# Q/K scratch hand-off reworked: waits before the scratch is rewritten, scratch writes iterated row-major over a new Q/K feature order

A Trainium2 kernel in raw Bass, reviewed for correctness before it was run.

## The reference

~~~python
import numpy as np
import jax
import jax.numpy as jnp
def _softmax(x, axis=-1):
    return jax.nn.softmax(x, axis=axis)
def _gelu(x):
    return jax.nn.gelu(x, approximate=True)
def _silu(x):
    return jax.nn.silu(x)
def _sigmoid(x):
    return jax.nn.sigmoid(x)
def _layernorm(x, axis=-1, eps=1e-05):
    m = jnp.mean(x, axis=axis, keepdims=True)
    v = jnp.var(x, axis=axis, keepdims=True)
    return (x - m) / jnp.sqrt(v + eps)
def _scatter_add(tgt, idx, src, axis=0):
    return tgt.at[idx].add(src)
def _segment_sum(src, seg, n):
    return jax.ops.segment_sum(src, seg, n)
kernel_name = 'mk_adaln_d1_jaxref_r8_a389e4'
def setup_inputs(seed: int=0):
    np.random.seed(seed)
    _w = jnp.asarray
    def _L0_attn_setup():
        import jax, jax.numpy as jnp
        import numpy as np
        N_HEADS = 16
        WINDOW = 32
        def _sliding_window_bias(seq_len: int) -> jnp.ndarray:
            i = jnp.arange(seq_len)[:, None]
            j = jnp.arange(seq_len)[None, :]
            allowed = jnp.abs(i - j) <= WINDOW
            return jnp.where(allowed, 0.0, -jnp.inf).astype(jnp.float32)
        key = jax.random.key(seed)
        ks = jax.random.split(key, 6)
        B, S, D = (2, 256, 128)
        std = 0.02
        x = jax.random.normal(ks[0], (B, S, D), dtype=jnp.float32)
        wq = jax.random.normal(ks[1], (D, D), dtype=jnp.float32) * std
        wk = jax.random.normal(ks[2], (D, D), dtype=jnp.float32) * std
        wv = jax.random.normal(ks[3], (D, D), dtype=jnp.float32) * std
        wo = jax.random.normal(ks[4], (D, D), dtype=jnp.float32) * std
        bq = jnp.zeros((D,), jnp.float32)
        bk = jnp.zeros((D,), jnp.float32)
        bv = jnp.zeros((D,), jnp.float32)
        bo = jnp.zeros((D,), jnp.float32)
        return {'x': x, 'wq': wq, 'bq': bq, 'wk': wk, 'bk': bk, 'wv': wv, 'bv': bv, 'wo': wo, 'bo': bo}
    _L0_attn_in = _L0_attn_setup()
    def _L0_ffn_setup():
        import jax, jax.numpy as jnp
        import numpy as np
        DIM = 128
        HIDDEN = 128
        NUM_EXPERTS = 8
        TOP_K = 2
        key = jax.random.key(seed)
        ks = jax.random.split(key, 8)
        std = 0.02
        x = jax.random.normal(ks[0], (2, 128, DIM), dtype=jnp.float32)
        gate_w = jax.random.normal(ks[1], (NUM_EXPERTS, DIM), dtype=jnp.float32) * std
        w1 = jax.random.normal(ks[2], (NUM_EXPERTS, DIM, HIDDEN), dtype=jnp.float32) * std
        w2 = jax.random.normal(ks[3], (NUM_EXPERTS, HIDDEN, DIM), dtype=jnp.float32) * std
        w3 = jax.random.normal(ks[4], (NUM_EXPERTS, DIM, HIDDEN), dtype=jnp.float32) * std
        w1s = jax.random.normal(ks[5], (1, DIM, HIDDEN), dtype=jnp.float32) * std
        w2s = jax.random.normal(ks[6], (1, HIDDEN, DIM), dtype=jnp.float32) * std
        w3s = jax.random.normal(ks[7], (1, DIM, HIDDEN), dtype=jnp.float32) * std
        return {'x': x, 'gate_w': gate_w, 'w1': w1, 'w2': w2, 'w3': w3, 'w1s': w1s, 'w2s': w2s, 'w3s': w3s}
    _L0_ffn_in = _L0_ffn_setup()
    _L0_c = _w((lambda *s: np.random.randn(*s).astype(np.float32) * 0.05)(16, 128))
    _L0_wmod = _w((lambda *s: np.random.randn(*s).astype(np.float32) * 0.05)(128, 6 * 128) * 128 ** (-0.5))
    _d = {'L0_attn_x': _L0_attn_in['x'], 'L0_attn_wq': _L0_attn_in['wq'], 'L0_attn_bq': _L0_attn_in['bq'], 'L0_attn_wk': _L0_attn_in['wk'], 'L0_attn_bk': _L0_attn_in['bk'], 'L0_attn_wv': _L0_attn_in['wv'], 'L0_attn_bv': _L0_attn_in['bv'], 'L0_attn_wo': _L0_attn_in['wo'], 'L0_attn_bo': _L0_attn_in['bo'], 'L0_ffn_gate_w': _L0_ffn_in['gate_w'], 'L0_ffn_w1': _L0_ffn_in['w1'], 'L0_ffn_w2': _L0_ffn_in['w2'], 'L0_ffn_w3': _L0_ffn_in['w3'], 'L0_ffn_w1s': _L0_ffn_in['w1s'], 'L0_ffn_w2s': _L0_ffn_in['w2s'], 'L0_ffn_w3s': _L0_ffn_in['w3s'], 'L0_c': _L0_c, 'L0_wmod': _L0_wmod}
    _x0 = _d['L0_attn_x']
    _d['L0_attn_x'] = jax.random.normal(jax.random.fold_in(jax.random.key(seed), 1), (16, 512, 128), dtype=_x0.dtype)
    del _x0
    return _d
def reference(L0_attn_x, L0_attn_wq, L0_attn_bq, L0_attn_wk, L0_attn_bk, L0_attn_wv, L0_attn_bv, L0_attn_wo, L0_attn_bo, L0_ffn_gate_w, L0_ffn_w1, L0_ffn_w2, L0_ffn_w3, L0_ffn_w1s, L0_ffn_w2s, L0_ffn_w3s, L0_c, L0_wmod):
    def _L0_attn_ref(x, wq, bq, wk, bk, wv, bv, wo, bo):
        import jax, jax.numpy as jnp
        import numpy as np
        N_HEADS = 16
        WINDOW = 32
        def _sliding_window_bias(seq_len: int) -> jnp.ndarray:
            i = jnp.arange(seq_len)[:, None]
            j = jnp.arange(seq_len)[None, :]
            allowed = jnp.abs(i - j) <= WINDOW
            return jnp.where(allowed, 0.0, -jnp.inf).astype(jnp.float32)
        B, S, D = x.shape
        H = N_HEADS
        dh = D // H
        scale = dh ** (-0.5)
        q = (x @ wq.T + bq).reshape(B, S, H, dh).transpose(0, 2, 1, 3)
        k = (x @ wk.T + bk).reshape(B, S, H, dh).transpose(0, 2, 1, 3)
        v = (x @ wv.T + bv).reshape(B, S, H, dh).transpose(0, 2, 1, 3)
        scores = jnp.einsum('bhqd,bhkd->bhqk', q, k) * scale
        scores = scores + _sliding_window_bias(S)[None, None]
        attn = jax.nn.softmax(scores, axis=-1)
        out = jnp.einsum('bhqk,bhkd->bhqd', attn, v)
        out = out.transpose(0, 2, 1, 3).reshape(B, S, D)
        return out @ wo.T + bo
    def _L0_ffn_ref(x, gate_w, w1, w2, w3, w1s, w2s, w3s):
        import jax, jax.numpy as jnp
        import numpy as np
        DIM = 128
        HIDDEN = 128
        NUM_EXPERTS = 8
        TOP_K = 2
        bs, slen, dim = x.shape
        xt = x.reshape(bs * slen, dim)
        logits = xt @ gate_w.T
        scores = jax.nn.softmax(logits.astype(jnp.float32), axis=1).astype(x.dtype)
        top_scores, sel = jax.lax.top_k(scores, TOP_K)
        sel_flat = sel.reshape(-1)
        order = jnp.argsort(sel_flat, stable=True)
        top_scores_sorted = top_scores.reshape(-1)[order]
        token_idx = order // TOP_K
        eid = sel_flat[order]
        routed_in = xt[token_idx] * top_scores_sorted[:, None]
        out_routed = jnp.zeros_like(routed_in)
        for e in range(NUM_EXPERTS):
            m = (eid == e)[:, None]
            xe = jnp.where(m, routed_in, 0.0)
            h = jax.nn.silu(xe @ w1[e]) * (xe @ w3[e])
            out_routed = out_routed + jnp.where(m, h @ w2[e], 0.0)
        hs = jax.nn.silu(xt @ w1s[0]) * (xt @ w3s[0])
        out = hs @ w2s[0]
        out = out.at[token_idx].add(out_routed)
        return out.reshape(bs, slen, dim)
    x = L0_attn_x
    mod = (_silu(L0_c) @ L0_wmod).reshape(L0_c.shape[0], 6, 1, -1)
    sa, ca, ga, sb, cb, gb = (mod[:, 0], mod[:, 1], mod[:, 2], mod[:, 3], mod[:, 4], mod[:, 5])
    ga = (2 * (ga >= 0) - 1) * jnp.maximum(jnp.abs(ga), 0.25)
    gb = (2 * (gb >= 0) - 1) * jnp.maximum(jnp.abs(gb), 0.25)
    h = _layernorm(x, axis=-1) * (1 + ca) + sa
    x = x + ga * _L0_attn_ref(h, L0_attn_wq, L0_attn_bq, L0_attn_wk, L0_attn_bk, L0_attn_wv, L0_attn_bv, L0_attn_wo, L0_attn_bo)
    h = _layernorm(x, axis=-1) * (1 + cb) + sb
    x = x + gb * _L0_ffn_ref(h, L0_ffn_gate_w, L0_ffn_w1, L0_ffn_w2, L0_ffn_w3, L0_ffn_w1s, L0_ffn_w2s, L0_ffn_w3s)
    return x
_drawn_inputs = setup_inputs
def setup_inputs(seed=0):
    import zlib
    import numpy as np
    out = dict(_drawn_inputs(seed))
    spreads = {'L0_attn_bq': (0.0, 0.8),
     'L0_attn_bk': (0.0, 0.8),
     'L0_attn_bv': (0.0, 0.8),
     'L0_attn_bo': (0.0, 0.324)}
    factors = {'L0_attn_wq': 8.0,
     'L0_attn_wk': 8.0,
     'L0_attn_wv': 8.0,
     'L0_attn_wo': 8.0,
     'L0_ffn_gate_w': 8.0,
     'L0_ffn_w1': 8.0,
     'L0_ffn_w2': 8.0,
     'L0_ffn_w3': 8.0,
     'L0_ffn_w1s': 8.0,
     'L0_ffn_w2s': 8.0,
     'L0_ffn_w3s': 8.0}
    for name, (base, spread) in spreads.items():
        noise = np.random.default_rng([zlib.crc32(name.encode()), seed]).standard_normal(out[name].shape)
        drawn = base * np.exp(spread * noise) if base else spread * noise
        out[name] = jnp.asarray(drawn.astype(out[name].dtype))
    for name, factor in factors.items():
        out[name] = (out[name] * factor).astype(out[name].dtype)
    return out
~~~

## The kernel before

This version failed with a data race:

~~~text
RaceCondition: Single-core race (core 0)
WRITE(q_scr) without proper synchronization with prior op READ(q_scr) that updates half_in1 to 128, but this WRITE only waited on half_in1 >= 112. Both are SDMA packets (numbered per (queue, engine) ring, over the whole run, in the order their producers registered them): prior is packets on HWDGE queue of SP (qSPDynamicHW) engines 0,1,2,3,4,5,6,7,8,9,10,11 (#51 on engine 0); current is packets on HWDGE queue of SP (qSPDynamicHW) engines 0,1,2,3 (#58 on engine 0): the two DMAs spray these bytes over their engines differently (or the simulator does not know which engine moves which byte of one o [cut]
Prior Instruction I-126 :  SP DMACopy wait:S[q_scr_w]>=96 out=[dt.float32@q4_set+4096:[[8192, 24], [1024, 4], [1, 256]]] in=[dt.float32@q_scr_set+256:[[512, 96], [1, 1], [1, 256]]] queue=qSPDynamicHW mode=Copy oob_is_err=True cce_op=AluOpType.bypass single_packet=False ant_dge_precooked=False  update:S[half_in1]+=16
Current Instruction I-135 :  SP DMACopy wait:S[q_h]>=3 out=[dt.float32@q_scr_set:[[49152, 4], [512, 32], [1, 512]]] in=[dt.float32@qh_set:[[512, 128], [1, 1], [1, 512]]] queue=qSPDynamicHW mode=Copy oob_is_err=True cce_op=AluOpType.bypass single_packet=False ant_dge_precooked=False  update:S[q_scr_w]+=16
~~~

Parts that the change does not touch are left out, as marked.

~~~python
import numpy as np
import concourse.bass as bass
from concourse import mybir
from contextlib import ExitStack
F32 = mybir.dt.float32
F32R = mybir.dt.float32r
BF16 = mybir.dt.bfloat16
U32 = mybir.dt.uint32
ALU = mybir.AluOpType
ACT = mybir.ActivationFunctionType
AX = mybir.AxisListType
B, S, D = 16, 512, 128
H, DH = 16, 8
HG, HJ = 4, 4
WIN = 32
NE = 8
SCALE = DH ** -0.5
EPS = 1e-5
NEG = -1e30
QB = 128
NQB = S // QB
MB = 32
NMB = S // MB
MK = MB + 2 * WIN
NPAIR = NMB // 2
HS = S // 2
HB = NMB // 2
NX = NE + 1
KROWS = 3 * D // HG
PRING = 4
TRING = 8
ACC = HG * MK
def ln_sems(sem, name):
    return {k: sem(f"{name}_{k}") for k in ("bn", "ve", "rstd", "xn", "tr", "h", "hh", "hl")}
def build(nc, x, w13, w2, wqkv, wo, gate, bias, borow, cT, wmod, out):
    ctx = ExitStack()
    with ctx:
        def sb(name, shape, dt=F32):
            return ctx.enter_context(nc.sbuf_tensor(name, shape, dt))
        def sem(name):
            return ctx.enter_context(nc.semaphore(name))
        q_scr = nc.dram_tensor("q_scr", (HJ, 3, 32, S), F32, kind="Internal").ap()
        k_scr = nc.dram_tensor("k_scr", (HJ, 3, 32, S), F32, kind="Internal").ap()
        m_scr = nc.dram_tensor("m_scr", (B, 2, D), F32, kind="Internal").ap()
        b_scr = nc.dram_tensor("b_scr", (B, D), F32, kind="Internal").ap()
        s_scr = nc.dram_tensor("s_scr", (NQB * NE, QB), F32, kind="Internal").ap()
# ... lines 47 to 62 left out
        ident = sb("ident", [128, 128])
        bmask = sb("bmask", [128, HJ])
        mhalf = sb("mhalf", [128, 1])
        spare = sb("spare", [128, 1])
# ... lines 67 to 74 left out
        hh = sb("hh", [128, S], F32R)
        hl = sb("hl", [128, S], F32R)
        bqs = sb("bqs", [128, 1])
        qh, ql = sb("qh", [128, S], F32R), sb("ql", [128, S], F32R)
        kh, kl = sb("kh", [128, S], F32R), sb("kl", [128, S], F32R)
        vt = sb("vt", [128, NMB, 32])
        vd = sb("vd", [128, NMB, HG, HJ, DH])
        q4 = sb("q4", [128, 2, HG, HJ, HS], F32R)
        k4 = sb("k4", [128, 2, HG, 3, HS], F32R)
        nmx = sb("nmx", [128, NMB, HG])
        acc = sb("acc", [128, NMB, HG])
        rs = sb("rs", [128, NPAIR, 2, HG])
        p = sb("p", [128, PRING, HG, MK])
        pt = sb("pt", [128, TRING, HG, 3, MB])
        o = sb("o", [128, S])
        yt = sb("yt", [128, NQB, D])
        x2 = sb("x2", [128, 2, NQB, D])
        h2h = sb("h2h", [128, 2, S], F32R)
        h2l = sb("h2l", [128, 2, S], F32R)
        rm, dl, ex = sb("rm", [128, NQB]), sb("dl", [128, NQB, NE]), sb("ex", [128, NQB, NE])
        es, er, sc = sb("es", [128, NQB]), sb("er", [128, NQB]), sb("sc", [128, NQB, NE])
        m8 = sb("m8", [128, NQB, 8])
        ix = sb("ix", [128, NQB, 8], U32)
        ixf = sb("ixf", [128, NQB, 2])
        sel = sb("sel", [128, 2, NQB, NE])
        selb = sb("selb", [128, NQB, NE])
        sm = sb("sm", [128, NE, NQB])
        smT = sb("smT", [NQB * NE, QB])
        sbc = sb("sbc", [128, NE, S])
        t, u = sb("t", [128, 2, S]), sb("u", [128, 2, S])
        th = sb("th", [128, 2, S])
        g = sb("g", [128, 2, S])
        start_o = pt[:].rearrange("p s g r q -> p (s g r q)")
        wm = start_o[:, 0:6 * D].rearrange("p (k d) -> p k d", k=6)
        wqf = start_o[:, 6 * D:9 * D].rearrange("p (k d) -> p k d", k=3)
        start_n = p[0:B].rearrange("p k g n -> p (k g n)")
        mraw, mneg, mabs, msgn = (start_n[:, 2 * D * i:2 * D * i + 2 * D].rearrange("p (k d) -> p k d", k=2)
                                  for i in range(4))
        bob, bo2 = start_n[:, 8 * D:9 * D], start_n[:, 9 * D:10 * D]
        land = sbc[:].rearrange("p e s -> p (e s)")
        w13f = land[:, 0:NX * 256].rearrange("p (e k n) -> p e k n", e=NX, k=2)
        w2f = land[:, NX * 256:NX * 384].rearrange("p (e n) -> p e n", e=NX)
        ps_s = ctx.enter_context(nc.psum_tensor("ps_s", [128, 2, 512], F32))
        ps = {n: ctx.enter_context(nc.psum_tensor(f"ps_{n}", [128, 512], F32))
              for n in ("O", "A", "B", "Y", "M0", "M1")}
        w_in = sem("w_in")
        e_in = sem("e_in")
        cst = sem("cst")
        cst_all = sem("cst_all")
        z_in = sem("z_in")
        s_th = sem("s_th")
        s_sv = sem("s_sv")
        s_sl = sem("s_sl")
        s_mod = sem("s_mod")
        s_md = sem("s_md")
        s_bo = sem("s_bo")
        s_mr = sem("s_mr")
        s_mw = sem("s_mw")
        s_ma = sem("s_ma")
        s_wh = sem("s_wh")
        s_wl = sem("s_wl")
        s_w2 = sem("s_w2")
        s_bq = sem("s_bq")
        l1, l2 = ln_sems(sem, "l1"), ln_sems(sem, "l2")
        x_in = sem("x_in")
        b_in = sem("b_in")
        xb_d = sem("xb_d")
        q_mm, k_mm, v_mm = sem("q_mm"), sem("k_mm"), sem("v_mm")
        q_h, k_h = sem("q_h"), sem("k_h")
        q_l, k_l = sem("q_l"), sem("k_l")
        vt_d, vd_d = sem("vt_d"), sem("vd_d")
        q_scr_w, k_scr_w = sem("q_scr_w"), sem("k_scr_w")
        half_in = [sem(f"half_in{h}") for h in range(2)]
        sc_mm = sem("sc_mm")
        mx_d = sem("mx_d")
        exp_d = sem("exp_d")
        rs_d = sem("rs_d")
        nm_d = sem("nm_d")
        tr_d = sem("tr_d")
        pv_mm = sem("pv_mm")
        o_d = sem("o_d")
        wg_d = sem("wg_d")
        wo_mm = sem("wo_mm")
        x2_d = sem("x2_d")
        g_mm = sem("g_mm")
        g_dl, g_ex = sem("g_dl"), sem("g_ex")
        g_ch = sem("g_ch")
        smt_mm, smt_cp = sem("smt_mm"), sem("smt_cp")
        s_wr = sem("s_wr")
        s_in = [sem(f"s_in{k}") for k in range(NE // 2)]
        a_mm, b_mm = sem("a_mm"), sem("b_mm")
        t_d, u_d = sem("t_d"), sem("u_d")
        th_d = sem("th_d")
        w_d = sem("w_d")
        g_d = sem("g_d")
        y_mm = sem("y_mm")
        f_d = sem("f_d")
        fin_d = sem("fin_d")
        out_d = sem("out_d")
        IDENT = 2
        NG = 11
        block = ctx.enter_context(nc.Block())
        def pipeline(eng, body):
            body(0, 0, attn=True, nxt=True, tail=False, old=False, new=False)
            body(1, 1, attn=True, nxt=True, tail=True, old=False, new=True)
            with eng.Fori(1, B // 2 - 1) as i:
                body(2 * i, 0)
                body(2 * i + 1, 1)
            body(B - 2, 0)
            body(B - 1, 1, nxt=False)
            body(B, 0, attn=False, nxt=False)
            body(B + 1, 1, attn=False, nxt=False, tail=False, new=False)
        def col(tile, k, b):
            return tile[:, k, bass.ds(b, 1)]
        OLD = ((2, 3), (4,), (5,), (6,), (7,), (8,), (), ())
        NEW = ((), (), (), (), (), (), (0,), (1,))
        @block.sync
        def _(sp):
            sp.dma_start(wqf, wqkv).then_inc(w_in, 16)
            sp.dma_start(ct[:], cT).then_inc(w_in, 16)
            sp.dma_start(wm, wmod).then_inc(w_in, 16)
            sp.dma_start(bia[:], bias).then_inc(w_in, 16)
            sp.dma_start(gw[:], gate).then_inc(w_in, 16)
            sp.dma_start(wom[:], wo).then_inc(w_in, 16)
            sp.dma_start(bob, borow.to_broadcast([B, D])).then_inc(w_in, 16)
            def load_x(b):
                sp.dma_start(xt[:], x[bass.ds(b, 1)].rearrange("o (a p) d -> p (o a) d", p=128)).then_inc(x_in, 16)
            def load_bias(b):
                sp.dma_start(brow[:], b_scr[bass.ds(b, 1)].to_broadcast([128, D])).then_inc(b_in, 16)
            def put_scratch(b):
                sp.wait_ge(q_h, b + 1)
                sp.dma_start(q_scr[:, 0], qh[:].bitcast(F32)).then_inc(q_scr_w, 16)
                sp.dma_start(q_scr[:, 2], qh[:].bitcast(F32)).then_inc(q_scr_w, 16)
                sp.wait_ge(q_l, b + 1)
                sp.dma_start(q_scr[:, 1], ql[:].bitcast(F32)).then_inc(q_scr_w, 16)
                sp.wait_ge(k_h, b + 1)
                sp.dma_start(k_scr[:, 0], kh[:].bitcast(F32)).then_inc(k_scr_w, 16)
                sp.dma_start(k_scr[:, 1], kh[:].bitcast(F32)).then_inc(k_scr_w, 16)
                sp.wait_ge(k_l, b + 1)
                sp.dma_start(k_scr[:, 2], kl[:].bitcast(F32)).then_inc(k_scr_w, 16)
            def load_half(b, h):
                keys = k_scr.rearrange("j c (d g) s -> (j c d) g s", g=HG)
                sp.wait_ge(q_scr_w, 48 * b + 48)
                for j in range(HJ):
                    sp.dma_start(q4[24 * j:24 * j + 24, h, :, j, :].bitcast(F32),
                                 q_scr[j].rearrange("c (d g) s -> (c d) g s", g=HG)[:, :, HS * h:HS * h + HS]
                                 ).then_inc(half_in[h], 16)
                sp.wait_ge(k_scr_w, 48 * b + 48)
                for role in range(3):
                    lo = max(HS * h + MB * (role - 1), 0)
                    hi = min(HS * h + HS + MB * (role - 1), S)
                    at = lo - HS * h - MB * (role - 1)
                    sp.dma_start(k4[0:KROWS, h, :, role, at:at + hi - lo].bitcast(F32),
                                 keys[:, :, lo:hi]).then_inc(half_in[h], 16)
            def spread_scores(b):
                sp.wait_ge(smt_cp, b + 1)
                sp.dma_start(s_scr, smT[:]).then_inc(s_wr, 16)
                sp.wait_ge(s_wr, 16 * b + 16)
                if isinstance(b, int) and b == 0:
                    sp.wait_ge(s_wl, 2)
                    sp.wait_ge(s_w2, 1)
                src = s_scr.rearrange("(o r) n -> o (r n)", o=1)
                for k in range(NE // 2):
                    if not (isinstance(b, int) and b == 0):
                        sp.wait_ge(u_d, NX * (b - 1) + 2 * k + 3)
                    sp.dma_start(sbc[:, 2 * k:2 * k + 2, :].rearrange("p e s -> p (e s)"),
                                 src[:, 2 * k * S:2 * k * S + 2 * S].to_broadcast([128, 2 * S])).then_inc(s_in[k], 16)
            def store(b):
                sp.wait_ge(fin_d, b + 1)
                sp.dma_start(out[bass.ds(b, 1)].rearrange("o (a p) d -> p (o a) d", p=128), yt[:]).then_inc(out_d, 16)
            load_x(0)
            sp.dma_start(w13f, w13).then_inc(e_in, 16)
            sp.dma_start(w2f, w2).then_inc(e_in, 16)
            put_scratch(0)
            sp.wait_ge(z_in, 1)
            sp.wait_ge(cst_all, 1)
            load_half(0, 0)
            load_half(0, 1)
            sp.wait_ge(s_mr, 1)
            sp.dma_start(m_scr, mrow[:, 0:2]).then_inc(s_mw, 16)
            sp.dma_start(b_scr, mrow[:, 2]).then_inc(s_mw, 16)
            sp.wait_ge(s_mw, 32)
            load_bias(0)
            src = m_scr.rearrange("(o b) k d -> o (b k d)", o=1).to_broadcast([128, B * 2 * D])
            sp.dma_start(mall[:].rearrange("p b k d -> p (b k d)"), src).then_inc(s_ma, 16)
            sp.wait_ge(xb_d, 1)
            load_x(1)
            load_bias(1)
            def body(b, par, attn=True, nxt=True, tail=True, old=True, new=True):
                if attn and not (isinstance(b, int) and b == 0):
                    sp.wait_ge(sc_mm, NMB * b)
                    load_half(b, 1)
                if nxt:
                    put_scratch(b + 1)
                    sp.wait_ge(sc_mm, NMB * b + HB)
                    load_half(b + 1, 0)
                    if not (isinstance(b, int) and b == B - 2):
                        sp.wait_ge(xb_d, b + 2)
                        load_x(b + 2)
                        load_bias(b + 2)
                if tail:
                    spread_scores(b - 1)
                if old:
                    store(b - 2)
            pipeline(sp, body)
            sp.wait_ge(out_d, 16 * B + 16)
        @block.gpsimd
        def _(pool):
            made = [0]
            def const(ins):
                made[0] += 1
                ins.then_inc(cst, 1)
                pool.wait_ge(cst, made[0])
            def keep(tile, pattern, base, cm, op=ALU.is_ge, val=NEG):
                const(nc.gpsimd.affine_select(out=tile, in_=tile, compare_op=op, fill=val, base=base,
                                              pattern=pattern, channel_multiplier=cm))
            def inverse(b, s, ln):
                pool.wait_ge(s["ve"], b + 1)
                nc.gpsimd.tensor_tensor(ln["rstd"][:], ln["ve"][:], mhalf[:].to_broadcast([128, NQB]),
                                        ALU.pow).then_inc(s["rstd"], 1)
            def gate_wo(b, first):
                if first:
                    pool.wait_ge(s_ma, 16)
                    pool.wait_ge(w_in, 112)
                else:
                    pool.wait_ge(wo_mm, b)
                nc.gpsimd.tensor_tensor(womg[:], wom[:], mall[:, bass.ds(b, 1), 0, :].rearrange("p o d -> p (o d)"),
                                        ALU.mult).then_inc(wg_d, 1)
            def add_bias(b, par, wait_x2):
                pool.wait_ge(x_in, 16 * b + 16)
                pool.wait_ge(b_in, 16 * b + 16)
                if wait_x2:
                    pool.wait_ge(x2_d, b - 1)
                nc.gpsimd.tensor_tensor(xb[:, par], xt[:], brow[:].unsqueeze(1).to_broadcast([128, NQB, D]),
                                        ALU.add).then_inc(xb_d, 1)
            def low_h1(b):
                pool.wait_ge(l1["hh"], b + 1)
                nc.gpsimd.tensor_tensor(hl[:], ln1["h"][:], hh[:].bitcast(F32), ALU.subtract).then_inc(l1["hl"], 1)
            def low_h2(b, par):
                pool.wait_ge(l2["hh"], b + 1)
                nc.gpsimd.tensor_tensor(h2l[:, par], ln2["h"][:], h2h[:, par].bitcast(F32),
                                        ALU.subtract).then_inc(l2["hl"], 1)
            def norm(b, n):
                pool.wait_ge(rs_d, NPAIR * b + n // 2 + 1)
                nc.gpsimd.tensor_tensor(p[:, n % PRING], p[:, n % PRING],
                                        rs[:, n // 2, n % 2, :].unsqueeze(2).to_broadcast([128, HG, MK]),
                                        ALU.mult).then_inc(nm_d, 1)
            def expand_v(b, h, first):
                pool.wait_ge(vt_d, b + 1)
                if not first:
                    pool.wait_ge(pv_mm, NMB * (b - 1) + HB * h + HB)
                rows = HB * HG
                nc.gpsimd.tensor_tensor(
                    vd[:, HB * h:HB * h + HB].rearrange("p k g j d -> p (k g) j d"),
                    vt[:, HB * h:HB * h + HB].rearrange("p k (g d) -> p (k g) d", g=HG).unsqueeze(2)
                    .to_broadcast([128, rows, HJ, DH]),
                    bmask[:].unsqueeze(1).unsqueeze(3).to_broadcast([128, rows, HJ, DH]),
                    ALU.mult).then_inc(vd_d, 1)
            def finish(b, par):
                pool.wait_ge(f_d, b + 1)
                nc.gpsimd.tensor_tensor(yt[:], yt[:], x2[:, par], ALU.add).then_inc(fin_d, 1)
            def expert(b, n, par):
                pool.wait_ge(u_d, NX * b + n + 1)
                nc.gpsimd.tensor_tensor(u[:, par], t[:, par], u[:, par], ALU.mult).then_inc(w_d, 1)
            nc.gpsimd.memset(mhalf[:], -0.5).then_inc(out_d, 16)
            const(nc.gpsimd.memset(ident[:], 0.0))
            keep(ident[:], [[-1, 128]], 0, 1, ALU.not_equal, 1.0)
            assert made[0] == IDENT
            inverse(0, l1, ln1)
            const(nc.gpsimd.memset(bmask[:], 1.0))
            keep(bmask[:], [[-32, HJ]], 0, 1, val=0.0)
            keep(bmask[:], [[32, HJ]], 31, -1, val=0.0)
            const(nc.gpsimd.iota(iota8[:], [[1, NE]], base=0, channel_multiplier=0,
                                 allow_small_or_imprecise_dtypes=True))
# ... lines 349 to 354 left out
            for h in range(2):
                keep(edge[:, h, :, 0], [[0, HG], [0, HB], [1, MB]], 0, -1)
                keep(edge[:, h, :, 2], [[0, HG], [0, HB], [-1, MB]], 0, 1)
            const(nc.gpsimd.memset(edge[:, 0, :, 0, 0].bitcast(F32), NEG))
            const(nc.gpsimd.memset(edge[:, 1, :, 2, HB - 1].bitcast(F32), NEG))
            nc.gpsimd.tensor_copy(q4[KROWS:128].rearrange("p h g j (q n) -> p (h g j) q n", q=MB),
                                  ident[KROWS:128, KROWS:128].unsqueeze(1).unsqueeze(3)
                                  .to_broadcast([MB, 2 * HG * HJ, MB, HB])).then_inc(cst_all, 1)
            pool.wait_ge(cst_all, 1)
            gate_wo(0, True)
            add_bias(0, 0, False)
            def body(b, par, attn=True, nxt=True, tail=True, old=True, new=True):
# ... lines 367 to 373 left out
                for s in range(NPAIR):
# ... lines 375 to 381 left out
                    if s == 0 and nxt:
                        inverse(b + 1, l1, ln1)
                    if s == 1 and attn and not (isinstance(b, int) and b == 0):
                        expand_v(b, 1, False)
                    if s == 2:
# ... lines 387 to 404 left out
        def _(act):
# ... lines 406 to 417 left out
            def high_h1(b, first):
                act.wait_ge(l1["h"], b + 1)
                if not first:
                    act.wait_ge(v_mm, b)
                nc.scalar.activation(hh[:], ln1["h"][:], ACT.Copy).then_inc(l1["hh"], 1)
            def high_q(b, first):
# ... lines 424 to 426 left out
                else:
                    act.wait_ge(q_scr_w, 48 * b)
                nc.scalar.activation(qh[:], ps["M1"][:], ACT.Identity, bias=bqs[:]).then_inc(q_h, 1)
            def high_k(b, first):
                act.wait_ge(k_mm, b + 1)
                if not first:
                    act.wait_ge(k_scr_w, 48 * b)
                nc.scalar.activation(kh[:], ps["M0"][:], ACT.Identity, bias=bia[:, 1:2]).then_inc(k_h, 1)
            def probabilities(b, n, first):
                act.wait_ge(mx_d, NMB * b + n + 1)
                if n >= PRING or not first:
                    act.wait_ge(tr_d, NMB * b + n - PRING + 1)
                for gg in range(HG):
                    last = nc.scalar.activation(p[:, n % PRING, gg, :], ps_s[:, n % 2, MK * gg:MK * gg + MK], ACT.Exp,
                                                bias=nmx[:, n, gg:gg + 1],
                                                accum_out=acc[:, n, gg:gg + 1])
                last.then_inc(exp_d, 1)
            def copy_o(b, first):
                act.wait_ge(pv_mm, NMB * b + NMB)
                if not first:
                    act.wait_ge(wo_mm, b)
                nc.scalar.activation(o[:], ps["O"][:], ACT.Copy).then_inc(o_d, 1)
# ... lines 449 to 456 left out
            def router_scores(b, first):
                act.wait_ge(smt_mm, b + 1)
                if not first:
                    act.wait_ge(s_wr, 16 * b)
                nc.scalar.activation(smT[:], ps["M1"][0:NQB * NE, 0:QB], ACT.Copy).then_inc(smt_cp, 1)
            def expert(b, n, par, first):
                if n == 0:
                    act.wait_ge(a_mm, NX * b + 1)
                    if not first:
                        act.wait_ge(w_d, NX * b - 1)
                        act.wait_ge(th_d, NX * b - 1)
                    nc.scalar.activation(t[:, par], ps["A"][:], ACT.Copy).then_inc(t_d, 1)
                    act.wait_ge(b_mm, NX * b + 1)
                    if not first:
                        act.wait_ge(g_d, NX * b - 1)
                    nc.scalar.activation(u[:, par], ps["B"][:], ACT.Copy).then_inc(u_d, 1)
                act.wait_ge(t_d, NX * b + n + 1)
                if n >= 2 or not first:
                    act.wait_ge(g_d, NX * b + n - 1)
                nc.scalar.activation(th[:, par], t[:, par], ACT.Tanh, scale=0.5).then_inc(th_d, 1)
# ... lines 477 to 483 left out
            def body(b, par, attn=True, nxt=True, tail=True, old=True, new=True):
                zero = isinstance(b, int) and b == 0
                one = isinstance(b, int) and b == 1
                def experts(s):
                    if old:
                        for n in OLD[s]:
                            expert(b - 2, n, (par + n) % 2, isinstance(b, int) and b == 2)
                    if new:
                        for n in NEW[s]:
# ... lines 493 to 517 left out
        def _(dve):
# ... lines 519 to 545 left out
            def normal(b, s, ln, src, first):
                dve.wait_ge(s["rstd"], b + 1)
                if not first:
                    dve.wait_ge(s["tr"], b)
                for a in range(NQB):
                    nc.vector.tensor_scalar(ln["xn"][:, a], src[:, a], ln["mv"][:, a, 0:1],
                                            ln["rstd"][:, a:a + 1], ALU.subtract, ALU.mult).then_inc(s["xn"], 1)
            def low_q(b, first):
# ... lines 554 to 556 left out
                else:
                    dve.wait_ge(q_scr_w, 48 * b)
                nc.vector.scalar_tensor_tensor(ql[:], ps["M1"][:], bqs[:], qh[:].bitcast(F32),
                                               ALU.add, ALU.subtract).then_inc(q_l, 1)
            def low_k(b, first):
                dve.wait_ge(k_h, b + 1)
                if not first:
                    dve.wait_ge(k_scr_w, 48 * b)
                nc.vector.scalar_tensor_tensor(kl[:], ps["M0"][:], bia[:, 1:2], kh[:].bitcast(F32),
                                               ALU.add, ALU.subtract).then_inc(k_l, 1)
            def turn_v(b, first):
                dve.wait_ge(v_mm, b + 1)
                if not first:
                    dve.wait_ge(vd_d, 2 * b)
                nc.vector.transpose(vt[:].rearrange("p k c -> p (k c)"), ps["M0"][:]).then_inc(vt_d, 1)
            def maximum(b, n):
                dve.wait_ge(sc_mm, NMB * b + n + 1)
                nc.vector.tensor_reduce(nmx[:, n, :], ps_s[:, n % 2, 0:ACC].rearrange("p (g k) -> p g k", g=HG),
                                        AX.X, ALU.max, negate=True).then_inc(mx_d, 1)
            def invert_sums(b, i):
                dve.wait_ge(exp_d, NMB * b + 2 * i + 2)
                nc.vector.reciprocal(rs[:, i], acc[:, 2 * i:2 * i + 2, :]).then_inc(rs_d, 1)
            def turn_p(b, n, first):
                dve.wait_ge(nm_d, NMB * b + n + 1)
                if n >= TRING:
                    dve.wait_ge(pv_mm, NMB * b + n - TRING + 2)
                elif not first:
                    dve.wait_ge(pv_mm, NMB * (b - 1) + min(n + TRING + 2, NMB))
                nc.vector.transpose(pt[:, n % TRING].rearrange("p g r q -> p (g r q)"),
                                    p[:, n % PRING].rearrange("p g k -> p (g k)")).then_inc(tr_d, 1)
            def residual(b, par, first):
                dve.wait_ge(xb_d, b + 1)
                if not first:
                    dve.wait_ge(fin_d, b - 1)
                dve.wait_ge(wo_mm, b + 1)
# ... lines 592 to 639 left out
            def combine(b, n, par, first):
                dve.wait_ge(th_d, NX * b + n + 1)
                dve.wait_ge(w_d, NX * b + n + 1)
                if n >= 2 or not first:
                    dve.wait_ge(y_mm, NX * b + n - 1)
                nc.vector.scalar_tensor_tensor(g[:, par], th[:, par], 1.0, u[:, par],
# ... lines 646 to 675 left out
            def body(b, par, attn=True, nxt=True, tail=True, old=True, new=True):
                zero = isinstance(b, int) and b == 0
                one = isinstance(b, int) and b == 1
                two = isinstance(b, int) and b == 2
                def open_t(s):
                    if old and OLD[s]:
# ... lines 682 to 746 left out
        def _(pe):
# ... lines 748 to 780 left out
            def scores(b, n, first):
                h, nl = n // HB, n % HB
                if nl == 0:
                    pe.wait_ge(half_in[h], 112 * b + 112)
                if n >= 2 or not first:
                    pe.wait_ge(exp_d, NMB * b + n - 1)
                for gg in range(HG):
                    last = mm(ps_s[:, n % 2, MK * gg:MK * gg + MK], heads[:, h, gg, nl:nl + HB * (HJ * MB - 1) + 1:HB],
                              k4[:, h, gg, :, MB * nl:MB * nl + MB], start=gg == 0, stop=gg == HG - 1)
                last.then_inc(sc_mm, 1)
            def values(b, kb, first):
                if kb % HB == 0:
                    pe.wait_ge(vd_d, 2 * b + kb // HB + 1)
                if kb == 0 and not first:
                    pe.wait_ge(o_d, b)
                pe.wait_ge(tr_d, NMB * b + min(kb + 2, NMB))
                lo, hi = max(kb - 1, 0), min(kb + 1, NMB - 1)
                for gg in range(HG):
                    r = slice(32 * gg, 32 * gg + 32)
                    runs = [[lo]]
                    for n in range(lo + 1, hi + 1):
                        if n % TRING == 0:
                            runs.append([])
                        runs[-1].append(n)
                    for run in runs:
                        n0, cnt = run[0], len(run)
                        at = ((n0 % TRING) * HG + gg) * 3 + kb - n0 + 1
                        src = blocks[:, at:at + (cnt - 1) * (3 * HG - 1) + 1:3 * HG - 1, :]
                        last = mm(ps["O"][r, MB * n0:MB * n0 + MB * cnt], vd[:, kb, gg].rearrange("p j d -> p (j d)"),
                                  src, start=kb == 0 and run is runs[0], stop=kb == NMB - 1, skip_group_check=True)
                last.then_inc(pv_mm, 1)
            def attn_out(b, nxt_v):
                pe.wait_ge(wg_d, b + 1)
                pe.wait_ge(o_d, b + 1)
                if nxt_v:
                    pe.wait_ge(vt_d, b + 2)
                for a in range(NQB):
                    last = mm(ps["M0"][:, D * a:D * a + D], o[:, QB * a:QB * a + QB], womg[:], start=True, stop=True)
                last.then_inc(wo_mm, 1)
            def router(b, nxt_q):
                pe.wait_ge(l2["h"], b + 1)
                if nxt_q:
                    pe.wait_ge(q_l, b + 3)
                for a in range(NQB):
                    last = mm(ps["M1"][:, NE * a:NE * a + NE], ln2["h"][:, QB * a:QB * a + QB], gw[:],
                              start=True, stop=True)
                last.then_inc(g_mm, 1)
            def router_t(b):
                pe.wait_ge(g_ch, NG * b + NG)
                nc.tensor.transpose(ps["M1"][0:NQB * NE, 0:QB], sm[:].rearrange("p e a -> p (e a)"),
                                    ident[:]).then_inc(smt_mm, 1)
            def down(b, n, par, first):
                pe.wait_ge(g_d, NX * b + n + 1)
                if n == 0 and not first:
                    pe.wait_ge(f_d, b)
                e = (n - 1) % NX
                for a in range(NQB):
                    last = mm(ps["Y"][:, QB * a:QB * a + QB], g[:, par, QB * a:QB * a + QB], w2s[:, e, :],
                              start=n == 0 and a == 0, stop=n == NX - 1, skip_group_check=True)
                last.then_inc(y_mm, 1)
            def expert(b, n, hpar, first):
                e = (n - 1) % NX
                if n == 0:
                    pe.wait_ge(l2["hl"], b + 1)
                    if first:
                        pe.wait_ge(s_wl, 2)
                        pe.wait_ge(s_w2, 1)
                if n >= 1 or not first:
                    pe.wait_ge(t_d, NX * b + n)
                exact3(ps["A"][:], w13h[:, e, 0, :], w13l[:, e, 0, :], h2h[:, hpar], h2l[:, hpar]).then_inc(a_mm, 1)
                if n >= 1 or not first:
                    pe.wait_ge(u_d, NX * b + n)
                exact3(ps["B"][:], w13h[:, e, 1, :], w13l[:, e, 1, :], h2h[:, hpar], h2l[:, hpar]).then_inc(b_mm, 1)
            pe.wait_ge(s_md, 1)
            pe.wait_ge(cst, IDENT)
            flip(0, l1, ln1, "M1")
            pe.wait_ge(s_wl, 1)
            project_q(0)
            project_k(0, False)
            project_v(0)
            def body(b, par, attn=True, nxt=True, tail=True, old=True, new=True):
                zero = isinstance(b, int) and b == 0
                one = isinstance(b, int) and b == 1
                two = isinstance(b, int) and b == 2
                for s in range(NPAIR):
                    if attn:
                        scores(b, 2 * s, zero)
                    if old and OLD[s]:
                        expert(b - 2, OLD[s][0], par, two)
                    if new and NEW[s]:
                        expert(b - 1, NEW[s][0], 1 - par, one)
                    if attn:
                        scores(b, 2 * s + 1, zero)
                    if old:
                        if s == 0:
                            down(b - 2, 1, 1 - par, two)
                            expert(b - 2, 3, par, two)
                        n = OLD[s][-1] - 1 if OLD[s] else NX - 1
                        if s < 7:
                            down(b - 2, n, (par + n) % 2, two)
                    if new and s == 7:
                        down(b - 1, 0, 1 - par, one)
                    if s == 1 and tail:
                        attn_out(b - 1, attn)
                    if s == 2 and nxt:
                        if tail and not one:
                            pe.wait_ge(smt_cp, b - 1)
                        flip(b + 1, l1, ln1, "M1")
                    if s == 3:
                        if tail:
                            flip(b - 1, l2, ln2, "M0")
                        if nxt:
                            project_q(b + 1)
                            project_k(b + 1, tail)
                    if s == 4 and tail:
                        router(b - 1, nxt)
                    if s == 5:
                        if nxt:
                            project_v(b + 1)
                        if tail:
                            router_t(b - 1)
                    if s > 0 and attn:
                        if s > 1:
                            values(b, 2 * s - 3, zero)
                        values(b, 2 * s - 2, zero)
                    if s == 0 and tail:
                        values(b - 1, NMB - 3, False)
                        values(b - 1, NMB - 2, False)
                        values(b - 1, NMB - 1, False)
            pipeline(pe, body)
def kernel(**inputs):
    import concourse.bacc as bacc
    from concourse.bass_utils import run_bass_kernel_spmd
    a = {k: np.asarray(x) for k, x in inputs.items()}
    order = np.arange(D).reshape(HG, HJ, DH).transpose(1, 2, 0).reshape(-1)
    vorder = np.arange(D).reshape(HG, HJ, DH).transpose(1, 0, 2).reshape(-1)
    lay = {
        "x": a["L0_attn_x"],
        "w13": np.stack([np.concatenate([a["L0_ffn_w1"], a["L0_ffn_w1s"]]),
                         np.concatenate([a["L0_ffn_w3"], a["L0_ffn_w3s"]])]).transpose(2, 1, 0, 3),
        "w2": np.concatenate([a["L0_ffn_w2"], a["L0_ffn_w2s"]]).transpose(1, 0, 2),
        "wqkv": np.stack([a["L0_attn_wq"][order], a["L0_attn_wk"][order], a["L0_attn_wv"][vorder]]).transpose(2, 0, 1),
        "wo": a["L0_attn_wo"].T,
        "gate": a["L0_ffn_gate_w"].T,
        "bias": np.stack([a["L0_attn_bq"][order], a["L0_attn_bk"][order], a["L0_attn_bv"], a["L0_attn_bo"]]).T,
        "borow": a["L0_attn_bo"][None],
        "cT": a["L0_c"].T,
        "wmod": a["L0_wmod"].reshape(D, 6, D),
    }
    nc = bacc.Bacc("TRN2", target_bir_lowering=False, num_devices=1)
    arrays, args = {}, []
    for name, x in lay.items():
        arrays[name] = np.ascontiguousarray(x)
        args.append(nc.dram_tensor(name, x.shape, F32, kind="ExternalInput").ap())
    args.append(nc.dram_tensor("out", (B, S, D), F32, kind="ExternalOutput").ap())
    build(nc, *args)
    r = run_bass_kernel_spmd(nc, [arrays], core_ids=[0])
    return r.results[0]["out"]
~~~

## The change

Before the next batch's Q and K overwrite the DRAM scratch, the SP queue should know that every load of the current batch out of that scratch has landed. `put_scratch` therefore waits on both `half_in` semaphores for all earlier batches. The Q and K weight rows are reordered on the host so that partition `p` is `4*r + j`. The scratch writes then start with a dimension of 32 instead of 4 and spread over all 16 DMA engines, while the contents of the scratch stay the same.

~~~diff
--- before.py
+++ after.py
@@ -201,18 +201,21 @@
                 sp.dma_start(xt[:], x[bass.ds(b, 1)].rearrange("o (a p) d -> p (o a) d", p=128)).then_inc(x_in, 16)
             def load_bias(b):
                 sp.dma_start(brow[:], b_scr[bass.ds(b, 1)].to_broadcast([128, D])).then_inc(b_in, 16)
             def put_scratch(b):
+                if not (isinstance(b, int) and b == 0):
+                    sp.wait_ge(half_in[0], 112 * b)
+                    sp.wait_ge(half_in[1], 112 * b)
                 sp.wait_ge(q_h, b + 1)
-                sp.dma_start(q_scr[:, 0], qh[:].bitcast(F32)).then_inc(q_scr_w, 16)
-                sp.dma_start(q_scr[:, 2], qh[:].bitcast(F32)).then_inc(q_scr_w, 16)
+                sp.dma_start(q_scr[:, 0].rearrange("j r s -> r j s"), qh[:].bitcast(F32)).then_inc(q_scr_w, 16)
+                sp.dma_start(q_scr[:, 2].rearrange("j r s -> r j s"), qh[:].bitcast(F32)).then_inc(q_scr_w, 16)
                 sp.wait_ge(q_l, b + 1)
-                sp.dma_start(q_scr[:, 1], ql[:].bitcast(F32)).then_inc(q_scr_w, 16)
+                sp.dma_start(q_scr[:, 1].rearrange("j r s -> r j s"), ql[:].bitcast(F32)).then_inc(q_scr_w, 16)
                 sp.wait_ge(k_h, b + 1)
-                sp.dma_start(k_scr[:, 0], kh[:].bitcast(F32)).then_inc(k_scr_w, 16)
-                sp.dma_start(k_scr[:, 1], kh[:].bitcast(F32)).then_inc(k_scr_w, 16)
+                sp.dma_start(k_scr[:, 0].rearrange("j r s -> r j s"), kh[:].bitcast(F32)).then_inc(k_scr_w, 16)
+                sp.dma_start(k_scr[:, 1].rearrange("j r s -> r j s"), kh[:].bitcast(F32)).then_inc(k_scr_w, 16)
                 sp.wait_ge(k_l, b + 1)
-                sp.dma_start(k_scr[:, 2], kl[:].bitcast(F32)).then_inc(k_scr_w, 16)
+                sp.dma_start(k_scr[:, 2].rearrange("j r s -> r j s"), kl[:].bitcast(F32)).then_inc(k_scr_w, 16)
             def load_half(b, h):
                 keys = k_scr.rearrange("j c (d g) s -> (j c d) g s", g=HG)
                 sp.wait_ge(q_scr_w, 48 * b + 48)
                 for j in range(HJ):
@@ -911,9 +914,9 @@
 def kernel(**inputs):
     import concourse.bacc as bacc
     from concourse.bass_utils import run_bass_kernel_spmd
     a = {k: np.asarray(x) for k, x in inputs.items()}
-    order = np.arange(D).reshape(HG, HJ, DH).transpose(1, 2, 0).reshape(-1)
+    order = np.arange(D).reshape(HG, HJ, DH).transpose(2, 0, 1).reshape(-1)
     vorder = np.arange(D).reshape(HG, HJ, DH).transpose(1, 0, 2).reshape(-1)
     lay = {
         "x": a["L0_attn_x"],
         "w13": np.stack([np.concatenate([a["L0_ffn_w1"], a["L0_ffn_w1s"]]),
~~~

## The check

The check is the build for the chip, then a run in the instruction-level simulator with its race detector on. The run must end, and the outputs must be finite and agree with the reference within bounds. The ways it can end:

A. it passes
B. a data race: two accesses to the same memory (SBUF, PSUM or DRAM) that nothing orders, a PSUM bank conflict among them
C. a semaphore race: a wait that different increments can meet, or an increment or clear that is not ordered with a wait and can change what the wait sees
D. deadlock or hang: instructions wait on each other for ever, whether the build finds the cycle, the simulator stops, or the run times out
E. NaN or inf turns up in an output or on the way
F. wrong values: finite, but they differ from the reference by more than the check allows
G. a read of memory that was never written or still holds another tile's data, or an access out of bounds
H. the build refuses the kernel: no space, an operand or instruction that the hardware rules do not allow, or a check of the builder such as low-precision accumulation
I. the chip stops the program with an error

## The review, before the run

**WAR on `q_scr` and `k_scr` (the reported race).** The readers are the seven DMAs of each `load_half(b, h)`: four for Q and three for K. Each adds 16 to `half_in[h]`, so one call adds 112. The writer is `put_scratch(b+1)` in `body(b)`.
- At `put_scratch(1)`, `load_half(0,0)` and `load_half(0,1)` have been issued. Both totals are 112 and both waits are 112.
- At `put_scratch(2)`, `load_half(1,0)` was issued in `body(0)` and `load_half(1,1)` at the top of `body(1)`. Both totals are 224 and both waits are 224.
- In general each semaphore's issued total equals `112 * b` when the wait is reached. The wait therefore passes only once every DMA has landed, and no later increment can fill it.
- The flagged read brought `half_in1` to 128, which is below 224. The K reads count on the same semaphores, so `k_scr` is covered too.

**Deadlock.** The new waits depend only on DMAs that SP issued earlier in program order. `load_half(b,1)` needs `sc_mm >= NMB*b`, which PE reaches from the previous batch alone. `put_scratch(0)` skips the waits. The last call is `put_scratch(15)` in `body(B-2)`, waiting for 1680 with 1680 issued. Inside `Fori` the value stays affine in `i`, like the waits already there.

**RAW and WAW on the scratch.** `load_half` waits `q_scr_w >= 48*b+48` and `k_scr_w >= 48*b+48`. Each is the full count of three writes, so both hazards are closed.

**`qh`, `ql`, `kh`, `kl` reuse.** `high_q` and `low_q` wait `q_scr_w >= 48*b`, and the K pair waits on `k_scr_w`. ACT waits before it raises `q_h`, so batch `b`'s increments cannot stand in for a missing one of batch `b-1`.

**Layout.** The new order is `transpose(2, 0, 1)` of (HG, HJ, DH), so p = 16d + 4g + j = 4(4d+g) + j. The destination view `"j r s -> r j s"` walks r outer and j inner, also p = 4r + j. Hence `q_scr[j, c, 4d+g]` holds feature (g, j, d) as before, and `load_half`'s `(d g)` split stays valid.
- Wq, Wk, bq and bk all use `order`.
- V keeps `vorder`, so `bmask`'s blocks of 32 and the transposed V are untouched.

**DMA form.** The destination becomes [[512,32],[49152,4],[1,512]] and the source stays 128 rows of 512. Counts match, and the former write already paired (4,32,512) with (128,512). The Trainium skill's page "DMA: Bandwidth & Descriptors" says the engine count is the largest number up to 16 that divides both slowest dims. That gives 16 for 32 and 128, where 4 and 128 gave 4. Each engine moves 8 source partitions and 2×4 destination rows, so shares agree. No dtype cast is involved.

**`q4` and `k4` reuse.** `load_half(b,1)` waits for all scores of b-1. `load_half(b+1,0)` waits `NMB*b + HB`, the end of the half that reads it. Safe.

**Uninitialised reads.** All three planes of both scratch tensors are written before they are read. The unloaded borders of `k4` and the zero rows of `q4` are prepared as before.

**Not exercised by the failed run.** It stopped in `body(1)`, so routing, experts and stores had yet to run.
- `spread_scores` rewrites `s_scr` with no explicit wait on `s_in` from the previous spread. The order has to come through DVE: expert 7 of b-2 opens in slot 4 and needs `s_in[3]`, while the router of b-1 is issued late in slot 4 and `router_t` waits `g_ch` in slot 5. This looks ordered, but the DVE lines are not shown.
- `sbc` reuse waits `u_d >= NX*(b-1)+2k+3`, which is expert 2k+2 of the previous batch. Correct.
- The t/u/g parity (b+n)%2 matches the running index 9b+n.
- `out_d` ends at 16·16+16, as waited.

**Numerics.** Permuting the terms of an 8-wide dot product consistently in Q and K leaves the scores unchanged.

Least trusted: the `s_scr` rewrite, whose ordering rests on unseen code.

A 0.75, B 0.11, C 0.02, D 0.02, E 0.01, F 0.05, G 0.01, H 0.02, I 0.01.

Forecast: A

## The result

The version passed the check.

## Why

**What the earlier run decides.** The failed version's report pairs I-126, a `q4` load that waits `S[q_scr_w]>=96`, with I-135, a write of `q_scr` that waits `S[q_h]>=3`. `load_half` waits `48 * b + 48`, so 96 is batch 1. The source offset of 256 is `HS * h` with h = 1, and only the first DMA of that call takes `half_in1` from 112 to 128. `put_scratch` waits `q_h` for `b + 1`, so 3 is `put_scratch(2)`. The missing order was from `load_half(1, 1)` to `put_scratch(2)`.

**Why `q_h` did not supply it.** PE runs `project_q(b + 1)` in slot 3. The first scores of half 1 come with n = 8, in slot 4, and in the PE lines shown only there does PE wait on `half_in[1]`. Half 0 is awaited at n = 0, before the projection, so its order probably already ran through PE. Lines of `high_q` are left out, so that part is inferred.

**What orders it now.** `sp.wait_ge(half_in[1], 112 * b)` stands in front of all six scratch writes. Seven DMAs of 16 make 112 per call. At `put_scratch(2)` both semaphores have 224 issued and 224 awaited, so the wait needs every load of both batches, K loads included. No later load has been issued that could fill the count.

**Slips that would have broken it.**
- Waiting for `112 * (b - 1)` gives 112 at `put_scratch(2)`. That is the value the report called insufficient.
- Waiting for `112 * b + 112` asks for 336 with 224 issued. SP would stand at the wait, in front of the loads that alone could raise it.
- Calling `put_scratch(b + 1)` before `load_half(b, 1)` in `body` would block in the same way.

**The respray does not replace the waits.** By the engine-count rule, the `q4` load has slowest dims 24 and 96, which gives 12 engines; the report lists engines 0 to 11. The old write had 4 and 128, which gives 4, as reported. The new write has 32 and 128, which gives 16. Load and write still spread differently, so ring order alone would not cover the bytes. No run with only one half of the change is shown.

**The layout pair.** `transpose(2, 0, 1)` puts feature (g, j, d) on partition 16d + 4g + j. The view `"j r s -> r j s"` sends partition 4r + j to `q_scr[j, c, r]` with r = 4d + g, the old contents. If only `order` had changed, partition 1 (g = 0, j = 1, d = 0) would land at j = 0, r = 1, where g = 1 belongs. Heads would mix and the values would be wrong. The passed comparison agrees with the pair being consistent.

**Not settled.** The report names the batch 2 write and not the batch 1 write; why the earlier one was not reported is not shown. The `s_scr` rewrite in `spread_scores` ran to the end without a report, but the DVE lines that order it are left out.

## On a chip

The order on the scratch rests on full completion counts, which the Trainium skill's page "DMA: Bandwidth & Descriptors" gives as the ordering a kernel author has between DMAs, so that repair should carry over. No chip run is shown, so speed and chip-side numerics, such as the activation tables' rounding ahead of the top-2 expert choice, stay open.

## The review in hindsight

The forecast was right. The deciding step was the count: "Both totals are 224 and both waits are 224", with the remark that "no later increment can fill it". It took the size of the wait from the number of DMAs per `load_half` and checked it against what SP had issued at that point. That closed the race and, with the check that `load_half(b,1)` needs only the previous batch's scores, the deadlock.

The layout step, p = 4(4d+g) + j against p = 4r + j, closed the layout's wrong-values case from the host lines and the DMA views.

It could have given the likely reason that the report names half 1: `project_q(b + 1)` comes in slot 3, and half 1 is first awaited in slot 4. It also did not say that the 16-engine write still differs from the 12-engine load, so the waits and not the respray carry the order. Neither gap changes the result. The review marked the `s_scr` rewrite, whose DVE lines are left out, as its least trusted point.

## What to carry to other kernels

When a DRAM scratch buffer is rewritten each trip, the writer must be ordered after the completion of the loads that read it; a signal that its new data is ready need not cover those loads. Count the DMAs per trip times 16, and check that the awaited value equals everything issued before that point in the queue's program order: less can leave a load in flight, and more blocks the queue where only later DMAs of that queue could raise the count. Sharing a queue does not replace the wait where the two DMAs spray the shared bytes over their engines differently. When a host-side permutation and a DMA view change together, write both as index formulas and compare them.
